# A change to a kernel

A Trainium2 kernel in raw Bass. Each change is traced through the code before it is run; then its result is given, and at the end why.

## The inputs

From the reference program:

~~~python
kernel_name = 'mk_decoder_preln_d1_seqx_r4_1e4f9d'
~~~

The reference program's inputs, by name, type and shape:

~~~text
x: float32 [2, 512, 1024]
ctx_4096: float32 [2, 1024, 1024]
L0_attn_q_codes: int32 [1024, 4096]
L0_attn_q_scales: float32 [8, 4096]
L0_attn_k_codes: int32 [1024, 1024]
L0_attn_k_scales: float32 [8, 1024]
L0_attn_v_codes: int32 [1024, 1024]
L0_attn_v_scales: float32 [8, 1024]
L0_attn_o_codes: int32 [4096, 1024]
L0_attn_o_scales: float32 [32, 1024]
L0_xattn_x1_scale: float32 [1]
L0_xattn_x1_zp: float32 [1]
L0_xattn_x2_scale: float32 [1]
L0_xattn_x2_zp: float32 [1]
L0_ffn_weight: float32 [1024, 1024]
~~~

## The kernel

This version passes the check below. Parts that the changes do not touch are left out, as marked.

~~~python
from contextlib import ExitStack
import numpy as np
import concourse.bass as bass
from concourse import mybir
ALU = mybir.AluOpType
ACT = mybir.ActivationFunctionType
AX_X = mybir.AxisListType.X
F32 = mybir.dt.float32
F16 = mybir.dt.float16
BF16 = mybir.dt.bfloat16
I32 = mybir.dt.int32
P = 128
B, S, D = 2, 512, 1024
NH, NKV, HD, GS = 32, 8, 128, 128
RF = NH // NKV
# ... lines 16 to 40 left out
SLOTS = B * RF
N_SLOTS = NKV * SLOTS
# ... lines 43 to 46 left out
    3: [("O", 0, 0), ("O", 0, 1)],
    4: [("O", 0, 2), ("O", 0, 3)],
    5: [("O", 1, 0), ("O", 1, 1), ("Q", 0, 0)],
    6: [("O", 1, 2), ("O", 1, 3), ("Q", 0, 1)],
    7: [("Q", 1, 0), ("Q", 1, 1)],
}
def slot_pieces(i, first, last):
    out, at = [], 0
    for s in range(SLOTS):
        for what in SLOT_PIECES.get(s, []):
            if what[0] == "Q" and s >= RF and last:
                continue
            if s == i and not (what[0] == "Q" and s < RF and first):
                out.append((at, what))
            at += 1
    return out
def piece_at(what, last=False):
    return next(at for s in range(SLOTS) for at, w in slot_pieces(s, False, last) if w == what)
CTX_GROUPS = B * KB // 4
PER_BODY = 16
BODY_BASE = FIRST_PIECES - 4
START = ([("roots", 0), ("norm", 0), ("norm", 1), ("constants", 0), ("norm", 2), ("norm", 3)]
         + [("split", 0), ("split", 1), ("piece", 0), ("piece", 1), ("split", 2), ("split", 3)]
         + [("piece", m) for m in range(2, 6)] + [("roots", TB), ("tile", 0)]
         + [("norm", t) for t in range(TB, TT)] + [("tile", 1)] + [("piece", 6), ("piece", 7)] + [("split", 4)]
         + [("split", 5), ("tile", 2), ("split", 6), ("piece", 8), ("piece", 9), ("split", 7), ("tile", 3)]
         + [("piece", 10), ("piece", 11)])
SCORE_UNITS = [[(3, 0)], [(2, 0), (0, 384)], [(1, 0)]]
SCORE_AT = {3: 0, 2: 512, 0: 896, 1: 1024}
SCORE_COL = {3: 0, 2: 1, 0: 2, 1: 3}
PROB_UNITS = [[(0, 0)], [(1, 0), (3, 384)], [(2, 0)]]
PROB_AT = {0: 0, 1: 512, 3: 896, 2: 1024}
# ... lines 79 to 86 stand in the diff
            return ctx.enter_context(nc.sbuf_tensor(name, shape, dt))
        def psum(name):
            return ctx.enter_context(nc.psum_tensor(name, [P, 2, 512], F32))
        def sem(name):
            return ctx.enter_context(nc.semaphore(name))
        x_acc = sb("x_acc", [P, TT, D], F32)
        hT = sb("hT", [P, 2, KB, TT * P], F16)
        k_sb = sb("k_sb", [P, NKV, 2, B * S], F16)
        v_sb = sb("v_sb", [P, NKV, 2, TT, HD], F16)
        w_a = sb("w_a", [P, 2, CHUNK], F16)
        w_b = sb("w_b", [P, 2, CHUNK], F16)
        ao = sb("ao", [P, B, RF, 2, S], F16)
        prob = sb("prob", [P, PROB_W], F32)
        probT = sb("probT", [P, 2, PROB_W], F16)
        q_sb = sb("q_sb", [P, 2, S], F16)
        rot = sb("rot", [P, S], F32)
        swapped = sb("swapped", [P, S], F32)
        cos_t = sb("cos_t", [P, S], F32)
        sin_t = sb("sin_t", [P, S], F32)
        stage_c = sb("stage_c", [P, 2, PIECE], I32)
        stage_s = sb("stage_s", [P, 2, PIECE], F32)
        q_scale_now = sb("q_scale_now", [P, 2, KB], F32)
        ident = sb("ident", [P, P], F32)
        ident_b = sb("ident_b", [P, P], BF16)
        mask_b = sb("mask_b", [P, P], BF16)
        stats = sb("stats", [P, LN_AT_ONCE, NB, 6], F32)
        mean_var = sb("mean_var", [P, LN_AT_ONCE, 2], F32)
        root = sb("root", [P, 4, LN_AT_ONCE], F32)
        neg_max = sb("neg_max", [P, 4], F32)
        row_sum = sb("row_sum", [P, 4], F32)
        row_inv = sb("row_inv", [P, 4], F32)
        scal = sb("scal", [P, 10], F32)
# ... lines 119 to 131 left out
        q_acc, q_part = wa32[:, 2, 0:S], [wa32[:, 2, S:2 * S], wa32[:, 3, 0:S]]
# ... lines 133 to 148 left out
        proj_ps, score_ps, probT_ps, out_ps = psum("proj_ps"), psum("score_ps"), psum("probT_ps"), psum("out_ps")
# ... lines 150 to 167 left out
        q_taken = sem("q_taken")
        q_summed = sem("q_summed")
        q_added = sem("q_added")
        proj_done = sem("proj_done")
        proj_swapped = sem("proj_swapped")
        proj_read = sem("proj_read")
# ... lines 174 to 180 left out
        exp_done = sem("exp_done")
        inv_ready = sem("inv_ready")
# ... lines 183 to 227 left out
        def piece_region(what):
            kind, a, b = what
            return (w_a, (2 * a + b) * PIECE) if kind == "Q" else (w_b, (TB * a + b) * PIECE)
        def body_base(g):
            return g * PER_BODY + BODY_BASE
        def cut_index(g, what):
            return g * (TB * NB) + (8 * KV_CHUNKS + TB * what[1] + what[2])
        def q_free(g, i, what):
            return (g if i >= RF else g - 1) * (SLOTS * KB) + (RF + what[1] + 1) * KB
# ... lines 237 to 245 left out
        def ctx_half(g, i):
            q = (g - 1) * SLOTS + i
# ... lines 248 to 251 left out
        def _(sp):
# ... lines 253 to 267 left out
            sp.wait_ge(q_done, KB * N_SLOTS)
# ... lines 269 to 277 left out
        def _(pe):
# ... lines 279 to 282 left out
            def proj_tile(n, r, w_at, stat_is_weight, tok, swait):
# ... lines 284 to 288 left out
                for kb in range(KB):
# ... lines 290 to 295 left out
                    last = three_products(proj_ps[:, r, :], stat, mov, kb == 0, kb == KB - 1)
# ... lines 297 to 307 left out
                c, j = divmod(n, 8)
                w = (w_a, w_b)[c % 2]
                if c < 2:
                    head, tok = j % RF, (j // RF) * S
                    proj_tile(n, n % 2, (w, head * KB * P), True, tok, (piece_done, 8 * c + 2 * head + 2))
                else:
                    proj_tile(n, n % 2, (w, 0), False, j * P, (piece_done, 8 * c + 8))
            pe.wait_ge(const_landed, 16 * 4)
            for t in range(TB):
                turn_h(t)
            pe.wait_ge(h_ready, 2 * TB)
            for n in range(TB):
                kv_tile(n)
                if n == 2:
                    for t in range(TB, TT - 1):
                        turn_h(t)
            turn_h(TT - 1)
            pe.wait_ge(h_ready, 2 * TT)
            for n in range(TB, KV_TILES):
                kv_tile(n)
            def q_block(p, i, g, kb):
                h, b = i % RF, i // RF
                if isinstance(g, int) and g == 0:
                    ready = 8 * KV_CHUNKS + 2 * h + 2
                else:
                    base = body_base(g) if h >= 2 else body_base(g - 1)
                    ready = base + (piece_at(("Q", h, 1)) + 1)
                if kb == 0:
                    pe.wait_ge(piece_done, ready)
                if kb < 2:
                    if isinstance(p, int) and p == 0:
# ... lines 339 to 349 stand in the diff
                                   start=l == 0, stop=l == 1)
                mm.then_inc(q_done, 1)
            def scores(p, i, g, u):
                b, r = i // RF, (3 * i + u) % 2
                if u == 0:
                    pe.wait_ge(proj_ready, p + (ROPE_KV + 1))
                if not (isinstance(p, int) and 3 * p + u < 2):
                    pe.wait_ge(exp_done, p * 3 + (u - 1))
                for qb, off in SCORE_UNITS[u]:
                    w = (qb + 1) * P
                    o = score_ps[:, r, off:off + w]
                    q = [q_sb[:, l, qb * P:(qb + 1) * P] for l in range(2)]
                    k = [k_sb[:, bass.ds(g, 1), l, b * S:b * S + w].rearrange("p a t -> p (a t)") for l in range(2)]
                    pe.matmul(o, q[0], k[0], start=True, stop=False)
                    pe.matmul(score_ps[:, r, off + w - P:off + w], ident_b[:, :], mask_b[:, :],
                              start=False, stop=False)
                    pe.matmul(o, q[0], k[1], start=False, stop=False)
                    mm = pe.matmul(o, q[1], k[0], start=False, stop=True)
                mm.then_inc(s_done, 1)
            def turn(p, i, u):
                r = (3 * i + u) % 2
                if u == 0:
                    pe.wait_ge(norm_done, p + 1)
                if not (isinstance(p, int) and 3 * p + u < 2):
                    pe.wait_ge(probT_ready, p * 3 + (u - 1))
                for kb, off in PROB_UNITS[u]:
                    for qb in range(kb, TB):
                        mm = pe.transpose(probT_ps[:, r, off + (qb - kb) * P:off + (qb - kb + 1) * P],
                                          prob[:, SCORE_AT[qb] + kb * P:SCORE_AT[qb] + (kb + 1) * P], ident[:, :])
                mm.then_inc(t_done, 1)
            def weigh(p, i, g, r):
# ... lines 381 to 390 left out
            def o_tile(g, i, k, r, heads):
# ... lines 392 to 394 left out
                if k == 0 and 0 in heads:
                    pe.wait_ge(ao_ready, g * SLOTS + RF * (back + 1))
# ... lines 397 to 408 left out
            def wait_out_bank(p, use):
                small = isinstance(p, int)
                if use == 0 and not (small and p < 2):
                    pe.wait_ge(ao_ready, min(p - 1, N_SLOTS) if small else p - 1)
                if use == 1 and not (small and p <= O_LAG):
                    pe.wait_ge(o_added, p * 2 + (-2 * O_LAG))
                if use == 2:
                    pe.wait_ge(o_added, p * 2 + (1 - 2 * O_LAG))
            def slot(g, i, after_o=lambda k: None):
                p = g * SLOTS + i
                known = isinstance(p, int)
                prev = (g, i - 1) if i else (g - 1, SLOTS - 1)
                nxt = (g, i + 1) if i < SLOTS - 1 else (g + 1, 0)
                has_prev = not (known and (p == 0 or p > N_SLOTS))
                has_scores = not (known and p >= N_SLOTS)
                has_next = not (known and p >= N_SLOTS - 1)
                has_o = not (known and p < O_LAG)
                blocks = iter(range(KB if has_next else 0))
                def next_blocks():
                    for _ in range(2):
                        kb = next(blocks, None)
                        if kb is not None:
                            q_block(p + 1, nxt[1], nxt[0], kb)
                if has_prev:
                    turn(p - 1, prev[1], 0)
                    turn(p - 1, prev[1], 1)
                next_blocks()
                if has_scores:
                    scores(p, i, g, 0)
                    scores(p, i, g, 1)
                next_blocks()
                if has_prev:
                    turn(p - 1, prev[1], 2)
                if has_scores and not has_next:
                    column_sums()
                if has_o:
# ... lines 445 to 456 stand in the diff
                if has_o:
                    wait_out_bank(p, 2)
                    o_tile(g, i, 1, out_bank(i, 2), range(RF))
                    after_o(1)
# ... lines 461 to 467 stand in the diff
                            pe.wait_ge(cc_ready, h + 1)
                        for k in range(KB):
                            mm = pe.matmul(proj_ps[:, h, :], ones_b[:, :], i2_tile(b * KB + k)[:, h * S:(h + 1) * S],
                                           start=(k == 0), stop=(k == KB - 1))
                        mm.then_inc(col_summed, 1)
            def turn_weights(t):
                pe.wait_ge(wf_ready, t + 1)
                banks = (score_ps, proj_ps)[t % 2]
                if t == 1:
                    pe.wait_ge(cc_ready, B * NB)
                if t >= 2:
                    pe.wait_ge(wf_split, 2 * t - 2)
                for u in range(2):
                    for k in range(4):
                        mm = pe.transpose(banks[:, u, k * P:(k + 1) * P],
                                          wf_out[:, t % 2, (4 * u + k) * P:(4 * u + k + 1) * P], ident[:, :])
                    mm.then_inc(wf_turned, 1)
            def turn_i1(t):
                pe.wait_ge(i1_ready, t + 1)
                if t >= 1:
                    pe.wait_ge(i1T_ready, t)
                i1_ps = probT_ps[:, 0, :].bitcast(BF16)
                for k in range(KB):
                    mm = pe.transpose(i1_ps[:, k * P:(k + 1) * P], i1[:, t % 2, k * P:(k + 1) * P], ident_b[:, :])
                mm.then_inc(i1_turned, 1)
            def cross(t):
                b = t // TB
                pe.wait_ge(i1T_ready, t + 1)
                if t == 0:
                    pe.wait_ge(wf_split, 2 * KB)
                for h in range(NB):
# ... lines 499 to 505 left out
            def turn_h3(t):
                pe.wait_ge(h3_ready, t + 1)
                for u in range(2):
                    if t == 0:
                        pe.wait_ge(o_added, 2 * N_SLOTS)
# ... lines 511 to 516 left out
            def dense(t):
                pe.wait_ge(h3_split, 2 * t + 2)
                for h in range(NB):
                    if t >= 1:
                        pe.wait_ge(y_ready, 2 * t - 1 + h)
                    for k in range(KB):
                        mm = three_products(proj_ps[:, h, :], lambda l: h3_T[:, t % 2, l, k, :],
# ... lines 524 to 527 left out
            def body(g, with_ctx=False):
                for i in range(SLOTS):
# ... lines 530 to 544 left out
        def _(act):
# ... lines 546 to 555 left out
            def piece(n, r, region, free=None):
# ... lines 557 to 560 left out
                act.activation(w[:, 0, col:col + PIECE], stage_s[:, r, :], ACT.Copy, scale=W_UP)\
                    .then_inc(piece_hi, 1)
            def swap(src, rope_n):
                if rope_n is not None:
                    act.wait_ge(rope_summed, rope_n)
                act.activation(swapped[0:64, :], src[64:128, :], ACT.Copy)
                act.activation(swapped[64:128, :], src[0:64, :], ACT.Copy).then_inc(proj_swapped, 1)
            def rope_part(n_rope, dst, free=None):
# ... lines 569 to 571 left out
                act.activation(dst, rot[:, :], ACT.Copy).then_inc(rope_hi, 1)
            def h_part(t):
                for u in range(2):
                    act.wait_ge(h_turned, 2 * t + u + 1)
                    act.activation(hT[:, 0, 4 * u:4 * u + 4, t * P:(t + 1) * P],
                                   h_banks[t % 3][:, u, :].rearrange("p (k t) -> p k t", k=4), ACT.Copy, scale=H_UP)\
                        .then_inc(h_hi, 1)
            def kv_piece(m):
                c, j = divmod(m, 8)
                piece(m, m % 2, ((w_a, w_b)[c % 2], j * PIECE), (proj_done, 8 * (c - 1)) if c >= 2 else None)
            def kv_part(n):
                c, j = divmod(n, 8)
                if c < 2:
                    head, tok = c * RF + j % RF, (j // RF) * S
                    act.wait_ge(proj_done, n + 1)
                    swap(proj_ps[:, n % 2, :], n if n else None)
                    rope_part(n, k_sb[:, head, 0, tok:tok + S])
                else:
                    act.wait_ge(proj_done, n + 1)
                    act.activation(v_sb[:, (c - 2) * RF:(c - 1) * RF, 0, j, :],
                                   proj_ps[:, n % 2, :].rearrange("p (h d) -> p h d", h=RF), ACT.Copy,
                                   scale=1.0 / (H_UP * W_UP)).then_inc(proj_swapped, 1)
            for what, n in START:
                if what == "roots":
                    next_roots(TB)
                else:
                    {"split": h_part, "piece": kv_piece, "tile": kv_part}.get(what, lambda n: None)(n)
            kv_piece(TB + 8)
            for n in range(TB, KV_TILES):
                if n + 9 < 8 * KV_CHUNKS:
                    kv_piece(n + 9)
                kv_part(n)
                if n == 8 * KV_CHUNKS - 6:
                    act.wait_ge(proj_done, 8 * (KV_CHUNKS - 1))
                    act.dma_start(q_scale_flat, q_scales).then_inc(q_scale_landed, 16)
            def q_take(p, i, kb):
                act.wait_ge(q_done, p * KB + (kb + 1))
                if kb == 0:
# ... lines 610 to 621 stand in the diff
            def probT_part(p, i, u):
                r = (3 * i + u) % 2
                act.wait_ge(t_done, p * 3 + (u + 1))
                if u == 0 and not (isinstance(p, int) and p == 0):
                    act.wait_ge(pv_done, p)
                act.activation(probT[:, 0, UNIT_AT[u]:UNIT_AT[u] + UNIT_W[u]], probT_ps[:, r, 0:UNIT_W[u]],
                               ACT.Copy, scale=P_UP).then_inc(probT_hi, 1)
            def exps(p, i, u):
                r = (3 * i + u) % 2
                act.wait_ge(max_ready, p * 2 + (1 if u < 2 else 2))
                if u == 0 and not (isinstance(p, int) and p == 0):
                    act.wait_ge(t_done, p * 3)
                for qb, off in SCORE_UNITS[u]:
                    w, c = (qb + 1) * P, SCORE_COL[qb]
                    ins = act.activation(prob[:, SCORE_AT[qb]:SCORE_AT[qb] + w], score_ps[:, r, off:off + w], ACT.Exp,
                                         bias=neg_max[:, c:c + 1], scale=SOFT_SCALE,
                                         accum_out=row_sum[:, c:c + 1])
                ins.then_inc(exp_done, 1)
            def cut_piece(g, at, what):
                if isinstance(g, int) and g == 0:
                    free = (proj_done, KV_TILES)
                elif what[1] == 0:
                    free = (o_done, g * 16 + (-4))
                else:
                    free = (o_done, g * 16)
                piece(cut_index(g, what), at % 2, piece_region(what), free)
            def slot(g, i, with_ctx=False):
                p = g * SLOTS + i
                known = isinstance(p, int)
                pi = (i - 1) % SLOTS
                first, last = first_and_last(g)
                has_prev = not (known and (p == 0 or p > N_SLOTS))
                has_scores = not (known and p >= N_SLOTS)
                has_next = not (known and p >= N_SLOTS - 1)
                if with_ctx:
                    q, _ = ctx_half(g, i)
                    tile = ctx_rows[bass.ds((g - 1) * 4 + i // 2, 1), :, (i % 2) * S:(i % 2 + 1) * S]
                    act.dma_start(ctx_raw[:, :], tile.rearrange("a p n -> (a p) n")).then_inc(ctx_landed, 16)
                if has_prev:
                    probT_part(p - 1, pi, 0)
                    probT_part(p - 1, pi, 1)
# ... lines 663 to 668 stand in the diff
                    exps(p, i, 0)
                    exps(p, i, 1)
# ... lines 671 to 676 stand in the diff
                if with_ctx:
                    act.wait_ge(ctx_landed, q * 16 + 16)
                    act.activation(ctx_raw[:, :], ctx_raw[:, :], ACT.Identity, scale=scal[:, 5:6],
# ... lines 680 to 687 stand in the diff
                if has_prev:
                    pb = pi // RF
                    act.wait_ge(pv_done, p)
                    if not (known and p - 1 < SLOTS):
                        act.wait_ge(o_done, g * 16 + (8 * pb - 8) if i else g * 16 - 12)
                    act.activation(ao[:, pb, pi % RF, 0, :], out_ps[:, (3 * i + 1) % 2, :], ACT.Copy,
                                   scale=O_UP / P_UP).then_inc(ao_hi, 1)
                if has_next:
                    q_hi(p + 1, False)
            for kb in BY_ACT:
                q_take(0, 0, kb)
            q_swap(0)
            q_hi(0, True)
            def body(g, with_ctx=False):
                for i in range(SLOTS):
                    slot(g, i, with_ctx)
            def weight_sums(t):
                act.wait_ge(wf_landed[t % 3], 16 * (t // 3 + 1))
                if t >= 2:
                    act.wait_ge(wf_diff, t - 1)
                act.activation(wf_sign[t % 2], wf_raw[t % 3], ACT.Abs, accum_out=sums[:, t % 2:t % 2 + 1])\
                    .then_inc(own_act, 1)
                act.wait_ge(own_act, t + 1)
                act.activation(wf_sign[t % 2], wf_raw[t % 3], ACT.Sign).then_inc(wf_abs, 1)
            def weight_hi(t):
                for u in range(2):
                    act.wait_ge(wf_turned, 2 * t + u + 1)
                    for k0, k1 in BW_RUNS[u]:
                        a, b = (k0 - 4 * u) * P, (k1 - 4 * u) * P
                        ins = act.activation(bw_T(k0, k1, 0)[:, :, t * P:(t + 1) * P],
                                             (score_ps, proj_ps)[t % 2][:, u, a:b].rearrange("p (k t) -> p k t", t=P),
                                             ACT.Copy, scale=F_UP)
# ... lines 720 to 730 left out
            def i1_T_part(t):
                act.wait_ge(i1_turned, t + 1)
                act.activation(i1_T[:, t % 2, :, :].rearrange("p k t -> p (k t)"),
                               probT_ps[:, 0, :].bitcast(BF16), ACT.Copy).then_inc(i1T_ready, 1)
            def h3_part(t):
                for u in range(2):
                    act.wait_ge(h3_turned, 2 * t + u + 1)
                    act.activation(h3_T[:, t % 2, 0, 4 * u:4 * u + 4, :],
                                   out_ps[:, u, :].rearrange("p (k t) -> p k t", k=4), ACT.Copy, scale=H_UP)\
# ... lines 740 to 743 left out
                    weight_sums(t)
                if t == 2:
                    slot(NKV, 0)
                if t == KB:
                    next_roots(2)
                    x1_scale(0)
                    x1_scale(1)
                    x1_sum(0)
                    x1_sum(1)
                weight_hi(t - 2)
            i1_T_part(0)
            for t in range(TT):
                more = t + 2 < TT
                next_roots(2 if more else 1)
                if more:
                    x1_scale(t + 2)
                if t + 1 < TT:
                    i1_T_part(t + 1)
                h3_part(t)
                if more:
                    x1_sum(t + 2)
        @block.gpsimd
        def _(pool):
            def sine(n_rope, n):
                pool.wait_ge(proj_swapped, n + 1)
                pool.tensor_tensor(swapped[:, :], swapped[:, :], sin_t[:, :], ALU.mult).then_inc(sin_done, 1)
            def norm(qb):
                at, w, col = SCORE_AT[qb], (qb + 1) * P, SCORE_COL[qb]
                return pool.tensor_tensor(prob[:, at:at + w], prob[:, at:at + w],
                                          row_inv[:, col:col + 1].broadcast_to([P, w]), ALU.mult)
            pool.wait_ge(const_landed, 16 * 4)
# ... lines 775 to 792 stand in the diff
                    if not (isinstance(p, int) and p >= N_SLOTS - 1):
                        sine(p + 17, p + (KV_TILES + 1))
                    pool.wait_ge(inv_ready, p * 2 + 2)
                    norm(1).then_inc(norm_done, 1)
            each_group(pool, body)
            for t in range(KB + 1):
                if t < KB:
                    pool.wait_ge(wf_abs, t + 1)
                    pool.tensor_scalar(wf_raw[t % 3], wf_raw[t % 3], 1.0, -1.0, ALU.min, ALU.max)\
                        .then_inc(wf_clipped, 1)
                if t >= 1:
                    pool.wait_ge(wf_diff, t)
                    pool.tensor_tensor(wf_out[:, (t - 1) % 2, :], wf_out[:, (t - 1) % 2, :], wf_raw[(t - 1) % 3],
                                       ALU.add).then_inc(wf_ready, 1)
        @block.vector
        def _(dve):
            chain = [0]
            def then_own(ins):
                chain[0] += 1
                ins.then_inc(own, 1)
                dve.wait_ge(own, chain[0])
            n_root = [0]
            def row_stats(c, t):
                for h in range(NB):
                    ins = dve.bn_stats(stats[:, c, h, :], x_acc[:, t, h * S:(h + 1) * S])
                return ins
            def row_roots(k, last):
                then_own(last)
                for c in range(k):
                    ins = dve.bn_aggr(mean_var[:, c, :], stats[:, c, :, :])
                then_own(ins)
                dve.tensor_scalar(root[:, 0, 0:k], mean_var[:, 0:k, 1], EPS, None, ALU.add).then_inc(var_ready, 1)
                n_root[0] += 1
                dve.wait_ge(root_ready, n_root[0])
                then_own(dve.reciprocal(root[:, 2, 0:k], root[:, 1, 0:k]))
                then_own(dve.tensor_tensor(root[:, 3, 0:k], root[:, 2, 0:k], root[:, 0, 0:k], ALU.mult))
                then_own(dve.tensor_tensor(root[:, 3, 0:k], root[:, 3, 0:k], root[:, 2, 0:k], ALU.mult))
                then_own(dve.tensor_scalar(root[:, 3, 0:k], root[:, 3, 0:k], -0.5, 1.5, ALU.mult, ALU.add))
# ... lines 831 to 834 left out
            def q_codes(n, r, region, free):
# ... lines 836 to 838 left out
                dve.tensor_scalar(w[:, 0, col:col + PIECE], stage_c[:, r, :], -CODE_ZERO, None, ALU.add)\
                    .then_inc(piece_done, 1)
            def piece_scale(n, r):
                dve.wait_ge(stage_landed[r], (n - r) * 16 + 32)
                dve.scalar_tensor_tensor(stage_s[:, r, :], stage_c[:, r, :], -CODE_ZERO, stage_s[:, r, :],
                                         ALU.add, ALU.mult).then_inc(piece_scaled, 1)
            def piece_lo(n, r, region):
                w, col = region
                dve.wait_ge(piece_hi, n + 1)
                dve.scalar_tensor_tensor(w[:, 1, col:col + PIECE], stage_s[:, r, :], W_UP, w[:, 0, col:col + PIECE],
                                         ALU.mult, ALU.subtract).then_inc(piece_done, 1)
# ... lines 850 to 853 left out
            def rope_sum(n, n_rope):
                dve.wait_ge(sin_done, n_rope + 1)
                dve.wait_ge(proj_read, n + 1)
                dve.tensor_tensor(rot[:, :], rot[:, :], swapped[:, :], ALU.add).then_inc(rope_summed, 1)
# ... lines 858 to 865 left out
            def kv_pieces(ms):
                for m in ms:
                    piece_scale(m, m % 2)
                for m in ms:
                    piece_lo(m, m % 2, ((w_a, w_b)[m // 8 % 2], m % 8 * PIECE))
            def kv_part(n):
                c, j = divmod(n, 8)
                if c < 2:
                    head, tok = c * RF + j % RF, (j // RF) * S
                    dve.wait_ge(proj_swapped, n + 1)
                    rope_cos(n, proj_ps[:, n % 2, :])
                    rope_sum(n, n)
                    rope_lo(n, k_sb[:, head, 0, tok:tok + S], k_sb[:, head, 1, tok:tok + S])
                else:
                    dve.wait_ge(proj_swapped, n + 1)
                    dve.scalar_tensor_tensor(
                        v_sb[:, (c - 2) * RF:(c - 1) * RF, 1, j, :],
                        proj_ps[:, n % 2, :].rearrange("p (h d) -> p h d", h=RF), 1.0 / (H_UP * W_UP),
# ... lines 884 to 902 left out
                dve.wait_ge(const_landed, 16 * 4)
                dve.tensor_copy(ident_b[:, :], ident[:, :])
                dve.tensor_copy(mask_b[:, :], swapped[:, 0:P])
            steps = {"roots": h_stats, "norm": h_norm, "split": h_split, "tile": kv_part, "constants": constants}
            for what, n in START:
                if what == "piece":
                    if n % 2:
                        kv_pieces([n - 1, n])
                else:
                    steps[what](n)
            dve.wait_ge(scal_landed, 16)
            dve.reciprocal(scal[:, 4:5], scal[:, 0:1])
            dve.reciprocal(scal[:, 5:6], scal[:, 2:3])
            dve.tensor_scalar(scal[:, 6:7], scal[:, 1:2], -1.0, Q_MID, ALU.mult, ALU.add)
            dve.tensor_scalar(scal[:, 7:8], scal[:, 3:4], -1.0, Q_MID, ALU.mult, ALU.add)
            dve.tensor_scalar(scal[:, 8:9], scal[:, 3:4], -float(CTX), Q_MID * CTX, ALU.mult, ALU.add)
            dve.tensor_tensor(scal[:, 9:10], scal[:, 0:1], scal[:, 2:3], ALU.mult)
            dve.memset(ones_b[:, :], 1.0).then_inc(scal_ready, 1)
            kv_pieces([TB + 8, TB + 9])
            for n in range(TB, KV_TILES):
                m = n + 9
                if TB < n and m < 8 * KV_CHUNKS:
                    kv_pieces([m])
                elif 8 * KV_CHUNKS <= m < FIRST_PIECES:
                    q_codes(m, m % 2, (w_a, m % 8 * PIECE), (proj_done, 8 * (KV_CHUNKS - 1)))
                if n == KV_TILES - 1:
                    dve.wait_ge(q_scale_landed, 16)
                    q_scales_of(0, 0)
                    q_scales_of(0, 1)
                kv_part(n)
            def q_sum_block(p, i, kb):
                dve.wait_ge(q_done, p * KB + (kb + 1))
# ... lines 935 to 948 stand in the diff
            def q_lo(p):
                rope_lo(p + 16, q_sb[:, 0, :], q_sb[:, 1, :])
            def probT_lo(p, i, u):
                at, w = UNIT_AT[u], UNIT_W[u]
                dve.wait_ge(probT_hi, p * 3 + (u + 1))
                dve.scalar_tensor_tensor(probT[:, 1, at:at + w], probT_ps[:, (3 * i + u) % 2, 0:w], P_UP,
                                         probT[:, 0, at:at + w], ALU.mult, ALU.subtract).then_inc(probT_ready, 1)
            def maxima(p, i, units):
                cols = []
                for u in units:
                    dve.wait_ge(s_done, p * 3 + (u + 1))
                    for qb, off in SCORE_UNITS[u]:
                        c = SCORE_COL[qb]
                        cols.append(c)
                        ins = dve.tensor_reduce(neg_max[:, c:c + 1], score_ps[:, (3 * i + u) % 2, off:off + (qb + 1) * P],
                                                AX_X, ALU.max)
                ins.then_inc(max_raw, 1)
                dve.wait_ge(max_raw, p * 2 + (1 if 0 in units else 2))
                lo, hi = min(cols), max(cols) + 1
                dve.tensor_scalar(neg_max[:, lo:hi], neg_max[:, lo:hi], -SOFT_SCALE, None, ALU.mult)\
                    .then_inc(max_ready, 1)
            def o_add(p, i, k):
                t = (2 * (i - O_LAG) + k) % 16
                tb, nh = TB * (t // 8) + t % 4, (t // 4) % 2
                dve.wait_ge(o_done, p * 2 + (k + 1 - 2 * O_LAG))
                xs = x_acc[:, tb, nh * S:(nh + 1) * S]
                dve.scalar_tensor_tensor(xs, out_ps[:, (3 * i + 2 * k) % 2, :], 1.0 / (O_UP * W_UP), xs,
                                         ALU.mult, ALU.add).then_inc(o_added, 1)
            def slot(g, i, after_o=lambda k: None, with_ctx=False):
                p = g * SLOTS + i
                known = isinstance(p, int)
                pi = (i - 1) % SLOTS
                first, last = first_and_last(g)
                has_prev = not (known and (p == 0 or p > N_SLOTS))
                has_scores = not (known and p >= N_SLOTS)
                has_next = not (known and p >= N_SLOTS - 1)
                has_o = not (known and p < O_LAG)
                def q_sum_blocks(*kbs):
                    if has_next:
                        for kb in kbs:
                            q_sum_block(p + 1, (i + 1) % SLOTS, kb)
                pieces = slot_pieces(i, first, last) if has_scores else []
                to_cut = [(body_base(g) + at, at % 2, what) for at, what in pieces if what[0] == "O"]
                plain = [(body_base(g) + at, at % 2, what) for at, what in pieces if what[0] == "Q"]
                if has_prev:
                    probT_lo(p - 1, pi, 0)
                    probT_lo(p - 1, pi, 1)
                if not (known and p >= N_SLOTS - 2):
                    q_scales_of(g if i < SLOTS - 2 else g + 1, (i + 2) % SLOTS)
# ... lines 998 to 1032 stand in the diff
                        .then_inc(ctx_ready, 1)
                if has_next:
                    q_sum(p + 1)
                elif has_scores:
                    weight_diff(0)
                    weight_diff(1)
                if has_prev:
                    dve.wait_ge(ao_hi, p)
                    dve.scalar_tensor_tensor(ao[:, pi // RF, pi % RF, 1, :], out_ps[:, (3 * i + 1) % 2, :],
                                             O_UP / P_UP, ao[:, pi // RF, pi % RF, 0, :],
                                             ALU.mult, ALU.subtract).then_inc(ao_ready, 1)
                if has_next:
                    q_lo(p + 1)
                for n, r, what in plain:
                    q_codes(n, r, piece_region(what), (q_done, q_free(g, i, what)))
                if has_o:
                    o_add(p, i, 1)
                    after_o(1)
            for kb in BY_DVE:
                q_sum_block(0, 0, kb)
            q_cos(0)
            q_sum(0)
            q_lo(0)
            def body(g, with_ctx=False):
                for i in range(SLOTS):
                    slot(g, i, with_ctx=with_ctx)
            def weight_diff(t):
                col = t % 2
                if t >= 2:
                    dve.wait_ge(wf_turned, 2 * t - 2)
                dve.wait_ge(wf_abs, t + 1)
                then_own(dve.tensor_scalar(sums[:, 2 + col:3 + col], sums[:, col:col + 1], 1.0 / D, None, ALU.mult))
# ... lines 1065 to 1067 left out
            def weight_lo(t):
                for u in range(2):
                    dve.wait_ge(wf_hi, 2 * t + u + 1)
                    for k0, k1 in BW_RUNS[u]:
                        a, b = (k0 - 4 * u) * P, (k1 - 4 * u) * P
                        cols = slice(t * P, (t + 1) * P)
                        ins = dve.scalar_tensor_tensor(
                            bw_T(k0, k1, 1)[:, :, cols],
                            (score_ps, proj_ps)[t % 2][:, u, a:b].rearrange("p (k t) -> p k t", t=P), F_UP,
                            bw_T(k0, k1, 0)[:, :, cols], ALU.mult, ALU.subtract)
                    ins.then_inc(wf_split, 1)
            def column_part():
                for b in range(B):
                    for h in range(NB):
                        dve.wait_ge(col_summed, b * NB + h + 1)
                        dve.tensor_scalar(cc[:, b, h * S:(h + 1) * S], proj_ps[:, h, :], scal[:, 8:9], scal[:, 6:7],
                                          ALU.add, ALU.mult).then_inc(cc_ready, 1)
            def x1_norm(t, c):
                normalise(xn[t % 2], t, c).then_inc(x1_normed, 1)
            def x1_quant(t):
                dve.wait_ge(x1_scaled, t + 1)
                then_own(dve.tensor_scalar(xn[t % 2], xn[t % 2], 0.0, ROUND, ALU.max, ALU.add))
                dve.tensor_scalar(xn[t % 2], xn[t % 2], ROUND + QMAX, ROUND + Q_MID,
                                  ALU.min, ALU.subtract).then_inc(x1_shifted, 1)
            def x2_part(t):
# ... lines 1093 to 1095 left out
                for h in range(NB):
                    dve.wait_ge(xat_done, 2 * t + h + 1)
                    y = (rot, swapped)[h][:, :]
                    dve.scalar_tensor_tensor(y, score_ps[:, h, :], sums[:, 6:7], cc[:, b, h * S:(h + 1) * S],
                                             ALU.add, ALU.add).then_inc(x2_ready, 1)
                dve.wait_ge(x2_ready, 2 * t + 2)
                for h in range(NB):
                    xs = x_acc[:, t, h * S:(h + 1) * S]
                    ins = dve.scalar_tensor_tensor(xs, (rot, swapped)[h][:, :], scal[:, 9:10], xs, ALU.mult, ALU.add)
# ... lines 1105 to 1114 left out
            def y_part(t, h):
                dve.wait_ge(ffn_done, 2 * t + h + 1)
                xs = x_acc[:, t, h * S:(h + 1) * S]
                dve.scalar_tensor_tensor(xs, proj_ps[:, h, :], 1.0 / (H_UP * F_UP), xs, ALU.mult, ALU.add)\
# ... lines 1119 to 1155 left out
def _stream(q, k, v, o, rows):
# ... lines 1157 to 1167 left out
    for g in range(NKV):
        for i in range(SLOTS):
# ... lines 1170 to 1213 left out
~~~

## The check

Each version is built for the chip and then run in the instruction-level simulator with its race detector on. The run must end, and the outputs must be finite and agree with the reference within bounds. A version can fail by a data race, a semaphore race, a deadlock, NaN or inf, wrong values, a read of memory that it has not written, or a refusal by the build. The simulator fills memory that was never written with NaN and refuses most reads of bytes that still belong to an earlier tile.

## Change 1, to the kernel above

~~~diff
--- before.py
+++ after.py
@@ -79,8 +79,8 @@
 PROB_W = 1280
 UNIT_AT = [0, 512, 1024]
 UNIT_W = [512, 512, 256]
-BY_ACT = (0, 2, 4)
-BY_DVE = (1, 3, 5, 6, 7)
+BY_ACT = (0, 2, 3, 4)
+BY_DVE = (1, 5, 6, 7)
 def build(nc, x_in, ctx_in, codes, scales, q_scales, q_scalars, ffn_w, rope_cos, rope_sin, ident_in, mask_in, out):
     with ExitStack() as ctx:
         def sb(name, shape, dt):
@@ -339,11 +339,11 @@
                         pe.wait_ge(proj_swapped, KV_TILES - 1 + kb)
                         pe.wait_ge(proj_read, KV_TILES - 1 + kb)
                     else:
-                        pe.wait_ge(q_summed, p * 5 + (kb - 1))
-                elif kb % 2:
-                    pe.wait_ge(q_summed, p * 5 + kb // 2)
+                        pe.wait_ge(q_summed, p * 4 + (kb - 1))
+                elif kb - 2 in BY_ACT:
+                    pe.wait_ge(q_taken, p * 4 + (BY_ACT.index(kb - 2) + 1))
                 else:
-                    pe.wait_ge(q_taken, p * 3 + kb // 2)
+                    pe.wait_ge(q_summed, p * 4 + (BY_DVE.index(kb - 2) + 1))
                 col = h * KB * P + kb * P
                 for l in range(2):
                     mm = pe.matmul(proj_ps[:, kb % 2, :], w_a[:, 0, col:col + P], hT[:, l, kb, b * S:(b + 1) * S],
@@ -445,12 +445,12 @@
                     wait_out_bank(p, 0)
                     o_tile(g, i, 0, out_bank(i, 0), (0, 1))
                 next_blocks()
+                if has_scores:
+                    scores(p, i, g, 2)
                 if has_o:
                     o_tile(g, i, 0, out_bank(i, 0), (2, 3))
                     after_o(0)
                 next_blocks()
-                if has_scores:
-                    scores(p, i, g, 2)
                 if has_prev:
                     wait_out_bank(p, 1)
                     weigh(p - 1, prev[1], prev[0], out_bank(i, 1))
@@ -461,7 +461,7 @@
             def column_sums():
                 pe.wait_ge(scal_ready, 1)
                 pe.wait_ge(ctx_ready, 2 * B * KB)
-                pe.wait_ge(q_summed, 5 * N_SLOTS)
+                pe.wait_ge(q_summed, 4 * N_SLOTS)
                 for b in range(B):
                     for h in range(NB):
                         if b:
@@ -610,12 +610,14 @@
                     act.wait_ge(q_scale_ready, p + 1)
                     act.wait_ge(proj_swapped, p + KV_TILES)
                     act.wait_ge(proj_read, p + KV_TILES)
+                elif kb == 4:
+                    act.wait_ge(q_added, p * 3 + 1)
                 elif not (isinstance(p, int) and p == 0):
-                    act.wait_ge(q_added, p * 2 + (kb // 2 - 2))
-                act.activation(q_part[kb // 2 - 1] if kb else q_acc, proj_ps[:, kb % 2, :], ACT.Copy,
+                    act.wait_ge(q_added, p * 3)
+                act.activation(q_part[kb % 2] if kb else q_acc, proj_ps[:, kb % 2, :], ACT.Copy,
                                scale=q_scale_now[:, i % 2, kb:kb + 1]).then_inc(q_taken, 1)
             def q_swap(p):
-                act.wait_ge(q_summed, p * 5 + 5)
+                act.wait_ge(q_summed, p * 4 + 4)
                 swap(q_acc, p + 16)
             def q_hi(p, first):
                 rope_part(p + 16, q_sb[:, 0, :], None if first else (s_done, p * 3))
@@ -663,6 +665,7 @@
                 if has_next:
                     q_take(p + 1, (i + 1) % SLOTS, 0)
                     q_take(p + 1, (i + 1) % SLOTS, 2)
+                    q_take(p + 1, (i + 1) % SLOTS, 3)
                 if has_prev:
                     probT_part(p - 1, pi, 2)
                 if has_scores:
@@ -671,6 +674,7 @@
                 if has_next:
                     q_take(p + 1, (i + 1) % SLOTS, 4)
                 if has_scores:
+                    exps(p, i, 2)
                     for at, what in slot_pieces(i, first, last):
                         if what[0] == "O":
                             cut_piece(g, at, what)
@@ -680,8 +684,6 @@
                                    bias=scal[:, 3:4]).then_inc(ctx_scaled, 1)
                 if has_next:
                     q_swap(p + 1)
-                if has_scores:
-                    exps(p, i, 2)
                 if not has_next and has_scores:
                     weight_sums(0)
                     weight_sums(1)
@@ -775,18 +777,21 @@
             for n in range(16):
                 sine(n, n)
             def q_add(p, j):
-                pool.wait_ge(q_taken, p * 3 + (j + 2))
-                pool.wait_ge(q_summed, p * 5 + (j + 2))
-                pool.tensor_tensor(q_acc, q_acc, q_part[j], ALU.add).then_inc(q_added, 1)
-            q_add(0, 0)
-            q_add(0, 1)
+                pool.wait_ge(q_taken, p * 4 + (j + 2))
+                if j == 1:
+                    pool.wait_ge(q_added, p * 3 + 1)
+                else:
+                    pool.wait_ge(q_summed, p * 4 + (1 if j == 0 else 2))
+                pool.tensor_tensor(q_acc, q_acc, q_part[j % 2], ALU.add).then_inc(q_added, 1)
+            for j in range(3):
+                q_add(0, j)
             sine(16, KV_TILES)
             def body(g, with_ctx=False):
                 for i in range(SLOTS):
                     p = g * SLOTS + i
                     if not (isinstance(p, int) and p >= N_SLOTS - 1):
-                        q_add(p + 1, 0)
-                        q_add(p + 1, 1)
+                        for j in range(3):
+                            q_add(p + 1, j)
                     pool.wait_ge(inv_ready, p * 2 + 1)
                     for qb in (3, 2, 0):
                         norm(qb)
@@ -935,14 +940,14 @@
                 if kb == 1:
                     dve.wait_ge(q_scale_ready, p + 1)
                     dve.wait_ge(q_taken, p * 3 + 1)
-                elif kb in (3, 7):
-                    dve.wait_ge(q_summed, p * 5 + (kb + 1) // 2 + (kb == 7) - 1)
+                elif kb == 7:
+                    dve.wait_ge(q_summed, p * 4 + 3)
                 else:
-                    dve.wait_ge(q_added, p * 2 + (kb - 4))
+                    dve.wait_ge(q_added, p * 3 + (kb - 3))
                 dve.scalar_tensor_tensor(q_acc, proj_ps[:, kb % 2, :], q_scale_now[:, i % 2, kb:kb + 1], q_acc,
                                          ALU.mult, ALU.add).then_inc(q_summed, 1)
             def q_cos(p):
-                dve.wait_ge(q_summed, p * 5 + 5)
+                dve.wait_ge(q_summed, p * 4 + 4)
                 rope_cos(p + 16, q_acc)
             def q_sum(p):
                 rope_sum(p + KV_TILES, p + 16)
@@ -998,35 +1003,34 @@
                 q_sum_blocks(1)
                 if has_scores:
                     maxima(p, i, (0, 1))
-                q_sum_blocks(3)
                 if has_prev:
                     probT_lo(p - 1, pi, 2)
                 for n, r, what in to_cut:
                     piece_scale(n, r)
                 q_sum_blocks(5)
+                if has_scores and not has_next:
+                    column_part()
+                if has_scores:
+                    maxima(p, i, (2,))
                 if has_scores:
                     dve.wait_ge(exp_done, p * 3 + 2)
                     dve.reciprocal(row_inv[:, 0:3], row_sum[:, 0:3]).then_inc(inv_ready, 1)
-                for n, r, what in to_cut:
-                    piece_lo(cut_index(g, what), r, piece_region(what))
-                if has_scores and not has_next:
-                    column_part()
                 if has_o:
                     o_add(p, i, 0)
                     after_o(0)
+                if has_scores:
+                    dve.wait_ge(exp_done, p * 3 + 3)
+                    dve.reciprocal(row_inv[:, 3:4], row_sum[:, 3:4]).then_inc(inv_ready, 1)
                 q_sum_blocks(6, 7)
-                if has_scores:
-                    maxima(p, i, (2,))
                 if has_next:
                     q_cos(p + 1)
+                for n, r, what in to_cut:
+                    piece_lo(cut_index(g, what), r, piece_region(what))
                 if with_ctx:
                     q, dst = ctx_half(g, i)
                     dve.wait_ge(ctx_scaled, q + 1)
                     dve.tensor_scalar(ctx_raw[:, :], ctx_raw[:, :], 0.0, ROUND, ALU.max, ALU.add)\
                         .then_inc(ctx_shifted, 1)
-                if has_scores:
-                    dve.wait_ge(exp_done, p * 3 + 3)
-                    dve.reciprocal(row_inv[:, 3:4], row_sum[:, 3:4]).then_inc(inv_ready, 1)
                 if with_ctx:
                     dve.wait_ge(ctx_shifted, q + 1)
                     dve.tensor_scalar(dst, ctx_raw[:, :], ROUND + QMAX, ROUND + Q_MID, ALU.min, ALU.subtract)\
~~~

### Trace

1. Hunks in order.
 - `BY_ACT`/`BY_DVE`: block 3 moves from DVE to ACT, making 4 and 4.
 - PE `q_block`: waits on `q_summed` (4 per slot) and `q_taken` (4 per slot), guarding `proj_ps` banks 0 and 1.
 - PE slot: `scores(p, i, g, 2)` moves ahead of the second `o_tile(..., (2, 3))`.
 - `column_sums`: total becomes `4 * N_SLOTS`.
 - ACT `q_take`: `q_added` waits and `q_part[kb % 2]`; `q_swap` waits `p * 4 + 4`.
 - ACT slot: adds `q_take(..., 3)`; `exps(p, i, 2)` moves before the cut pieces.
 - Pool: three `q_add` per slot on `q_acc`, `q_part`.
 - DVE `q_sum_block`: kb 7 and the `q_added` waits; `q_cos` waits `p * 4 + 4`.
 - DVE slot: block 3 dropped, maxima of unit 2 and both reciprocals moved earlier, `piece_lo` later, `column_part` moved.

2. PE bank reuse. Is each `proj_ps[:, kb % 2, :]` read before kb overwrites it? For slot p:
 - kb 0 waits `q_summed >= 4p - 1` (kb 6 of p-1) and kb 1 waits `4p` (kb 7).
 - kb 2: 0 is in `BY_ACT`, so `q_taken >= 4p + 1`. kb 3: 1 is DVE's, so `q_summed >= 4p + 1`.
 - kb 4: `q_taken >= 4p + 2`. kb 5: 3 is ACT's at index 2, so `q_taken >= 4p + 3`. kb 6: `q_taken >= 4p + 4`. kb 7: 5 is DVE's at index 1, so `q_summed >= 4p + 2`.
 Every count names the reader of kb - 2, so the banks close at p = 1 and 63 alike; at p = 0, kb 0 and kb 1 wait on `proj_swapped` and `proj_read` instead.

3. `q_part` reuse. kb 2 writes `q_part[0]`, kb 3 writes `q_part[1]`, kb 4 writes `q_part[0]`. kb 4 waits `q_added >= 3p + 1`, which is `q_add(p, 0)`, the reader of kb 2's data. kb 2 and 3 wait `q_added >= 3p`, all adds of the previous slot. At p = 0 there is no earlier add. Closed.

4. Pool adds.
 - j = 0 waits `q_taken >= 4p + 2` (kb 2) and `q_summed >= 4p + 1` (DVE kb 1).
 - j = 1 waits `q_taken >= 4p + 3` (kb 3) and its own `q_added >= 3p + 1`.
 - j = 2 waits `q_taken >= 4p + 4` (kb 4) and `q_summed >= 4p + 2` (DVE kb 5).
 DVE kb 5 waits `q_added >= 3p + 2`, kb 6 waits `3p + 3`, kb 7 waits `q_summed >= 4p + 3`. The chain on `q_acc` from kb 1 onward is: DVE 1, add 0, add 1, DVE 5, add 2, DVE 6, DVE 7. It is serial, provided DVE 1 starts after ACT's kb 0.

5. The start of that chain. ACT kb 0 writes `q_acc` through `q_part[kb % 2] if kb else q_acc` and increments `q_taken`. DVE kb 1 reads and rewrites `q_acc`. Its wait is a context line of the diff: `dve.wait_ge(q_taken, p * 3 + 1)`. The diff leaves it alone, yet ACT now makes four `q_taken` increments a slot.
 - p = 0: needs 1, waits 1. Correct.
 - p = 1: kb 0 brings the count to 5; the wait asks for 4, reached by kb 4 of slot 0.
 - p = 2: needs 9, waits 7.
 - p = 63: needs 253, waits 190.
 From p = 1 the wait is satisfied by the increments of earlier slots.

6. Does another line order ACT kb 0 before DVE kb 1 for the same p?
 - `dve.wait_ge(q_done, p * KB + (kb + 1))` asks for PE's kb 1. PE issues kb 0 and kb 1 in one `next_blocks()`. kb 1 waits `q_summed >= 4p`, which belongs to p-1. PE's first wait on `q_taken` of this slot is at kb 2, so `q_done` carries nothing from ACT's take of kb 0.
 - `q_scale_ready >= p + 1` concerns scales; ACT waits for it before taking kb 0, not after.
 - `probT_lo(p - 1, pi, 1)` waits `probT_hi`; ACT's `probT_part` calls for units 0 and 1 come before `q_take(..., 0)` in its slot, so they order only earlier ACT work.
 - Queue order on DVE adds nothing about ACT. The Trainium skill (the big-picture architecture page) says engines run in parallel and synchronize only through semaphores.
 No printed line closes it. ACT's write of `q_acc` [128, 512] and DVE's read and write of the same bytes are unordered.

7. Is the pairing reachable? At body slot 0, ACT does `probT_part` only if `has_prev`, then `q_take(1, 1, 0)`, waiting `q_done >= 9`. DVE reaches `q_sum_blocks(1)` for slot 1 waiting `q_done >= 10` and `q_taken >= 4`. That 4 is already needed by the prologue's `q_add(0, 2)`. The overlap lies between ACT's copy and one matmul pair on PE, so on a fast ACT the values could still come right, but the ordering is absent either way.

8. Deadlock from the reordering. PE order: kb 2 and 3, turn 2, `o_tile` (0, 1), kb 4 and 5, `scores` unit 2, `o_tile` (2, 3), kb 6 and 7, `weigh`.
 - `scores` unit 2 waits `exp_done >= 3p + 1`, ACT's unit 0 exps. ACT gets there after takes 0, 2, 3 and probT unit 2, all fed by earlier PE work.
 - DVE sum 5 needs PE kb 5 and adds 0, 1, which need takes 2, 3. Satisfied.
 - `maxima(p, i, (2,))` then follows PE's unit 2; `o_add(p, i, 0)` needs `o_tile` (2, 3), after it. DVE sums 6, 7 need only take 4 and add 2.
 - ACT `exps(p, i, 2)` waits `max_ready`, given before DVE waits `exp_done >= 3p + 3`. `cut_piece` follows DVE's `piece_scale`; `q_swap` needs sum 7, issued before `piece_lo`. No cycle.

9. Last scored slot, p = 63. `column_sums` waits `q_summed >= 256`, and 64 slots of four give 256. DVE's `column_part` now sits before `maxima` of unit 2; PE issues `column_sums` before unit 2, so `col_summed` arrives without needing that maximum. Closed. `cc_ready`'s producer moves with it.

10. Unit 2 bank: `(3 * i + 2) % 2` equals unit 0's bank, and the wait for exps unit 0 frees it. The row-inverse of column 3 waits `exp_done >= 3p + 3`, as before. Closed.

11. Weighing. The PSUM, `q_part`, Pool and slot-order changes hold up. The stale multiplier 3 on `q_taken` lets DVE kb 1 touch `q_acc` while ACT may still be writing it, from slot 1 on. Wrong values would be only a timing-dependent consequence; the missing order exists on every schedule. The forecast is that the race detector stops at `q_acc`.

Verdict before the run: it fails with a data race (chance of passing: 4 in 100).

### Result

The version failed with a data race.

~~~text
RaceCondition: Single-core race (core 0)
READ(w_a) without proper synchronization with prior op WRITE(w_a) which is Activation instruction #128, but this READ is only synchronized with Activation instructions through #127.
Prior Instruction I-6265 : ACT Activation wait:S[proj_read]>=33 out=[dt.float32@w_a_set+2048:[[4096, 128], [1, 512]]] in=[dt.float32@proj_ps_set:[[1024, 128], [1, 512]], 0, dt.float32@q_scale_now_set+8:[[16, 128], [1, 1]], 0] func=ActivationFunctionType.Copy  update:S[q_taken]++1
Current Instruction I-9954 : DVE TensorScalarPtr wait:S[q_taken]>=4 out=[dt.float32@w_a_set+2048:[[4096, 128], [1, 512]]] in=[dt.float32@proj_ps_set+512:[[1024, 128], [1, 512]], dt.float32@q_scale_now_set+9:[[16, 128], [1, 1]], dt.float32@w_a_set+2048:[[4096, 128], [1, 512]]] op0=AluOpType.mult reverse0=False op1=AluOpType.add reverse1=False apply_transpose=False is_tensor_scalar_addr=False is_scalar_tensor_tensor=True is_tensor_tensor_scan=False negate_second_output=False  update:S[q_summed]++1
~~~

## Trying a fix

Step 5 found it. The DVE instruction I-9954 waits `S[q_taken]>=4`, which is `p * 3 + 1` at p = 1. I-6265 is ACT's kb 0 copy into `q_acc` (in `w_a`), `q_taken` increment 5. The repair must supply `p * 4 + 1`.

~~~diff
--- before.py
+++ after.py
@@ -940,5 +940,5 @@
                 if kb == 1:
                     dve.wait_ge(q_scale_ready, p + 1)
-                    dve.wait_ge(q_taken, p * 3 + 1)
+                    dve.wait_ge(q_taken, p * 4 + 1)
                 elif kb == 7:
                     dve.wait_ge(q_summed, p * 4 + 3)
~~~

With four takes a slot, `p * 4 + 1` counts exactly ACT's kb 0 of the same p, so DVE kb 1 follows that write of `q_acc`. ACT needs nothing from this DVE step before that take, so no cycle arises. The other printed `q_taken` waits already use 4. The remaining risk is a stale count in left-out lines or a fault in the moved `piece_lo` that this race hid; both look unlikely. Chance of passing: 90 in 100.

The patched version passed the check.

The pass confirms that `p * 4 + 1` closes this race and that no further fault stops the simulator; the patched version was not run on a chip. It cures the fault: DVE's block 1 follows ACT's block 0 of the same slot, the order the code needs. It gives up no part of the change, only an overlap that was never safe. The printed code shows no other place to mend.

## Why change 1 failed

A wait for at least a count orders its engine after a write only if the count cannot be reached before that write is complete. The rule rests on the message, which asks for an order between a write and a later read of the same bytes.

Before the change ACT took three blocks per slot, so `p * 3 + 1` named the block 0 take exactly, at every p.

A chip has the same missing order: the Trainium skill's architecture page says engines run in parallel and synchronize only through semaphores. DVE could add onto stale `q_acc`, or ACT could overwrite its sum; whether timing exposes it is not run.

The trace in hindsight. The forecast was right, and step 5 decided it. Step 6 rightly found no other line ordering the pair.

Two side remarks are wrong, and neither bears on the fault. Step 1 says both reciprocals moved earlier: only the one for column 3 did, while the one for columns 0 to 2 now follows `column_part` and the unit 2 maxima, which it used to precede. Step 8 says that DVE sums 6 and 7 need only take 4 and add 2: `q_sum_block` also waits on `q_done` for PE's blocks 6 and 7, which PE issues after `o_tile` (2, 3).

The counts of steps 5 and 9 hold when recounted. Steps 8 and 9 rested partly on left-out lines, such as those inside `weigh` and `o_tile`. The patched version keeps the whole reordering and passed, which settles the doubts of steps 2 to 4 and 8 to 10 for the simulator.

To carry over. When a change alters how many times a semaphore rises per iteration, as moving work between engines can, search every wait on that semaphore, including unchanged context lines, and recompute its multiplier at the second iteration, because the first, where the index is 0 as p is here, cannot show an error in the multiplier.
